# A change to a kernel

A Trainium2 kernel in raw Bass. Each change is traced through the code before it is run; then its result is given, and at the end why.

## The inputs

The reference program's inputs, by name, type and shape:

~~~text
L0_attn_x: float32 [8, 1024, 128]
L0_attn_Wq: float32 [128, 128]
L0_attn_bq: float32 [128]
L0_attn_Wk: float32 [128, 128]
L0_attn_bk: float32 [128]
L0_attn_Wv: float32 [128, 128]
L0_attn_bv: float32 [128]
L0_attn_Wo: float32 [128, 128]
L0_attn_bo: float32 [128]
L0_ffn_Wg: float32 [8, 128]
L0_ffn_W1: float32 [8, 512, 128]
L0_ffn_b1: float32 [8, 512]
L0_ffn_Wo: float32 [128, 256]
L0_ffn_bo: float32 [128]
L1_attn_Wq: float32 [128, 128]
L1_attn_bq: float32 [128]
L1_attn_Wk: float32 [128, 128]
L1_attn_bk: float32 [128]
L1_attn_Wv: float32 [128, 128]
L1_attn_bv: float32 [128]
L1_attn_Wo: float32 [128, 128]
L1_attn_norm_w: float32 [8]
L1_ffn_shared_w1: float32 [512, 128]
L1_ffn_shared_b1: float32 [512]
L1_ffn_shared_w2: float32 [128, 512]
L1_ffn_shared_b2: float32 [128]
L1_ffn_router_w: float32 [8, 128]
L1_ffn_router_b: float32 [8]
L1_ffn_spec_w1: float32 [8, 512, 128]
L1_ffn_spec_b1: float32 [8, 512]
L1_ffn_spec_w2: float32 [8, 128, 512]
L1_ffn_spec_b2: float32 [8, 128]
~~~

## The kernel

This version passes the check below. Parts that the changes do not touch are left out, as marked.

~~~python
import itertools
from contextlib import ExitStack
import concourse.bass as bass
from concourse import mybir
from concourse.alu_op_type import AluOpType as ALU
P = 128
D = 128
SEQS, SEQ = 8, 1024
TOKENS = SEQS * SEQ
T = SEQ // P
H, DH = 16, 8
E = 8
FF = 512
ROWS = 256
UNROLL = 4
REGION = TOKENS + ROWS
ROUTED = 2 * TOKENS // ROWS + E
# ... lines 18 to 21 left out
DUMMY = E * REGION
X1_SHARED = DUMMY + ROWS
XW = D + 2
YROWS = 2 * TOKENS
NDIFF = 5
C_IDENT, C_BLOCK, C_PREFIX, C_STATE = 0, 128, 256, 384
C_SHIFT = C_STATE + NDIFF * 32
C_HEAD = C_SHIFT + 4 * 128
# ... lines 30 to 34 left out
C_JOB = C_SIN + T * DH
C_TOKEN = C_JOB + ROUTED
C_PAD = C_TOKEN + TOKENS // P
JOBS = (ROUTED, ROUTED + SHARED)
NC_COLS = C_PAD + ROWS // P
R_QKV0, R_O0, R_QKV1, R_GATE = 0, 384, 512, 896
NR_COLS = R_GATE + E
EPS = 1e-5
def program(nc, x_in, consts, bias_row, w_attn0, w_attn1, w_gate, w_out0, w_exp0, w_exp1, b_out0, b_out1,
            norm_w, out, xs, ys):
    fp32, bf16, i32 = mybir.dt.float32, mybir.dt.bfloat16, mybir.dt.int32
    f32r = mybir.dt.float32r
    ACT, AX = mybir.ActivationFunctionType, mybir.AxisListType
    def flat(a):
        return a.rearrange("p a d -> p (a d)")
    def at(i, n):
        return slice(i, i + n) if isinstance(i, int) else bass.DynSlice(i, n)
    with ExitStack() as ctx:
        def sb(name, shape, dt=fp32):
            return ctx.enter_context(nc.sbuf_tensor(name, shape, dt))
        def sem(name):
            return ctx.enter_context(nc.semaphore(name))
        X = sb("X", [P, SEQS * T, D])
        K = sb("K", [P, NC_COLS])
        WA = [sb(f"WA{n}", [P, 4 * D]) for n in range(2)]
        WG = [sb(f"WG{n}", [P, E]) for n in range(2)]
# ... lines 61 to 63 left out
        ones16 = sb("ones16", [P, P], bf16)
        gains = sb("gains", [P, T * SEQS, 2])
        carry = [sb(f"carry{n}", [P, E]) for n in range(2)]
# ... lines 67 to 72 left out
        ident = K[:, C_IDENT:C_IDENT + P]
        block = K[:, C_BLOCK:C_BLOCK + P]
        xn = sb("xn", [P, T, D])
        xnT = sb("xnT", [P, T * P])
        qk = sb("qk", [P, T, 2 * D])
# ... lines 78 to 84 stand in the diff
        rs = sb("rs", [P, 3, 2 * T])
        mx = sb("mx", [P, 2, 2 * H])
        den = sb("den", [P, T, H])
# ... lines 88 to 94 stand in the diff
        stds = sb("stds", [P, 2, 2])
        bn1 = sb("bn1", [P, 2, 6])
        bn2 = sb("bn2", [P, 2, 6])
# ... lines 98 to 134 left out
        banks = [ctx.enter_context(nc.psum_tensor(f"bank{n}", [P, 512], fp32)) for n in range(8)]
# ... lines 136 to 144 left out
        def s(name):
            if name not in S:
                S[name] = sem(name)
# ... lines 148 to 155 stand in the diff
                     "a1_p a1_mask2 a1_sums a1_scopy a1_idx2 "
                     "a1_scat0 a1_scat1 a1_scat2 a1_scat3 a1_scat4 a1_scat5 a1_scat6 a1_scat7 "
# ... lines 158 to 160 left out
        for n in range(2):
            for name in "table pads".split():
                s(f"{name}{n}")
            for name in ("xt cols h sig act y ysb st", "xt cols h act y ysb st")[n].split():
                for u in range(2):
                    s(f"b{n}_{name}{u}")
            for m in range(UNROLL):
                for name in "x w spot".split():
                    s(f"b{n}_{name}{m}")
# ... lines 170 to 188 stand in the diff
            word, n = words[eng is not nc.vector], next(spots)
            eng.wait_ge(signal, value)
            eng.tensor_tensor(word[:, n:n + 1], word[:, 0:1], word[:, 0:1], ALU.add)
        LAST = (JOBS[0] // UNROLL - 1, JOBS[1] // UNROLL - 1)
        LEAD = (0, AHEAD // UNROLL)
        TAIL = JOBS[1] // UNROLL - BEHIND // UNROLL
        def every_group(eng, n, run):
# ... lines 196 to 200 left out
            else:
                run(1)
                with eng.Fori(2, TAIL) as i:
                    run(i)
                for i in range(TAIL, LAST[1] + 1):
                    run(i)
        def natural(n, i):
# ... lines 208 to 217 stand in the diff
            return (i, m + 1) if m + 1 < UNROLL else (i + 1, 0)
        def before(i, m):
            return (i, m - 1) if m > 0 else (i - 1, UNROLL - 1)
        def wait_earlier(eng, signal, value):
            if not isinstance(value, int) or value > 0:
                eng.wait_ge(signal, value)
# ... lines 224 to 237 left out
        def need(eng, signal, i, n, each=1, more=0):
            value = each * (T * i + n) + more
            wait_earlier(eng, signal, min(value, each * TOKENS // P) if isinstance(value, int) else value)
        def need_apart(eng, signal, i, n, each=1):
            value = each * (T * i + n)
            if not isinstance(value, int):
                wait_apart(eng, signal, value, settle=False)
            elif value > 0:
                eng.wait_ge(signal, value)
# ... lines 247 to 263 stand in the diff
            v.tensor_reduce(lr[:, 0, :], gates, AX.X, ALU.max)
            v.drain()
            v.tensor_tensor(tmp, gates, spread(lr[:, 0, :]), ALU.subtract).then_inc(dmax, 1)
            beside(0)
            v.wait_ge(p_ready, i + 1)
            v.tensor_reduce(lr[:, 1, :], prob, AX.X, ALU.add)
            v.scalar_tensor_tensor(tmp, prob, 1.0, rank, ALU.is_equal, ALU.mult)
            v.drain()
            v.tensor_reduce(lr[:, 3, :], tmp, AX.X, ALU.max)
# ... lines 273 to 279 stand in the diff
            beside(3)
            v.drain()
            v.tensor_reduce(lr[:, 2, :], pos, AX.X, ALU.max)
            beside(4)
# ... lines 284 to 301 left out
            v.tensor_tensor(mask16[:, :, :], hot1, hot2, ALU.add).then_inc(mask, 1)
            beside(9)
            v.drain()
            beside(10)
# ... lines 306 to 315 stand in the diff
            v.drain()
            v.tensor_reduce(lr[:, 4, :], hot1, AX.X, ALU.add)
# ... lines 318 to 327 stand in the diff
        def make_table(v, n):
            cnt, til, cum, gap = (lr[:, k, :] for k in range(4))
            whole = lr[:, 4, :].bitcast(i32)
            jobs = K[0:1, C_JOB:C_JOB + ROUTED]
# ... lines 332 to 359 left out
            v.tensor_tensor(table[n][:, :], jw[:, 2, :], jw[:, 0, :], ALU.add).then_inc(s(f"table{n}"), 1)
# ... lines 361 to 365 left out
        tiles = range(T)
        @block_.sync
        def _(sp):
            def load_x(b):
                sp.dma_start(X[:, T * b:T * (b + 1), :], x_in[b * SEQ:(b + 1) * SEQ, :]
                             .rearrange("(t p) d -> p t d", p=P)).then_inc(s("a0_x"), 16)
# ... lines 372 to 374 left out
            sp.dma_start(K[:, :], consts).then_inc(s("const_in"), 16)
            sp.dma_start(WA[0][:, :], w_attn0).then_inc(s("w_in"), 16)
            sp.dma_start(WA[1][:, :], w_attn1).then_inc(s("w_in"), 16)
            for n in range(2):
                sp.dma_start(WG[n][:, :], w_gate[n]).then_inc(s("w_in"), 16)
# ... lines 380 to 387 left out
            for b in range(1, SEQS):
                sp.wait_ge(s("a0_x"), 16 * b)
# ... lines 390 to 403 left out
            def load_rows(n, i, m, row):
# ... lines 405 to 408 left out
                own = slice(1, D + 1) if natural(n, i) else slice(0, XW)
# ... lines 410 to 433 left out
            def body(i):
                def step(r, stage):
                    def load_got(i, t):
                        need(sp, s("a1_ln1"), i, t - T + 1)
                        sp.dma_start(got[:, t, :, :].rearrange("p c d -> p (c d)"),
                                     ys[0][at(2 * (SEQ * i + P * t), 2 * P), :].rearrange("(p c) d -> p (c d)", c=2))\
                            .then_inc(s(f"got{t}"), 16)
                    def store(i, t):
                        need(sp, s("a1_ln2"), i, t + 1)
                        sp.dma_start(xs[1][at(X1_SHARED + SEQ * i + P * t, P), 1:D + 1], xn2[:, t, 1:D + 1])\
                            .then_inc(s(f"a1_nat{t % 4}"), 16)
                    stage(8, load_got)
                    stage(-3, store)
                stream(i, step)
            each_body(sp, body)
            sp.wait_ge(s("setup_done"), 1)
            for m in range(4):
                sp.wait_ge(s(f"a1_nat{m}"), 16 * SEQS * T // 4)
# ... lines 452 to 469 left out
            def store_pair(p):
                sp.wait_ge(s("c_sum"), p + 1)
                sp.dma_start(out[ROWS * p:ROWS * (p + 1), :].rearrange("(t p) d -> p t d", p=P),
                             X[:, 2 * p:2 * p + 2, :]).then_inc(s("c_store"), 16)
            brought = stored = 0
            for step in range(BEHIND):
# ... lines 476 to 479 left out
                else:
                    done = pairs_done(step - 4)
# ... lines 482 to 493 left out
        def _(g):
            g.memset(vpad[:, :, :, :].rearrange("p t g c -> p (t g c)"), 0.0)
            g.memset(words[1][:, :], 0.0)
            g.memset(pads[:, :, :], 0.0)
            g.drain()
# ... lines 499 to 510 stand in the diff
                        return
                    for m in range(UNROLL):
                        u = m % 2
                        wait_apart(g, s(f"b{n}_ysb{u}"), use(i, m) + 1, settle=(m == 0))
                        for a_ in range(ROWS // P):
                            g.indirect_dma_start(ys[n], bass.IndirectOffsetOnAxis(spot[m][:, a_:a_ + 1], 0),
# ... lines 517 to 525 stand in the diff
            def body(i):
                def step(r, stage):
                    def causal(i, t):
                        need_apart(g, s("a1_sqr"), i, t + 1)
                        all_scores = score[:, t % 2, :, :, :].rearrange("p a b c -> p (a b) c")
                        g.affine_select(out=all_scores, in_=all_scores, compare_op=ALU.is_ge, fill=0.0, base=0,
                                        pattern=[[0, H], [1, P]], channel_multiplier=-1)\
                            .then_inc(s("a1_mask"), 1)
                    def scatter_tile(i, t):
                        need_apart(g, s("a1_idx2"), i, t + 1)
                        g.tensor_copy(xn2[:, t, 0:1], K[:, at(C_TOKEN + T * i + t, 1)])
                        g.drain()
                        for c in range(2):
                            g.indirect_dma_start(xs[1], bass.IndirectOffsetOnAxis(idx[:, t, c:c + 1], 0),
                                                 xn2[:, t, 0:XW], None).then_inc(s(f"a1_scat{t}"), 16)
                    stage(0, causal)
                    stage(-8, scatter_tile)
                stream(i, step)
# ... lines 544 to 546 left out
        def _(a):
            def experts(n):
                def act_group(i):
                    for m in range(UNROLL):
                        k, u = use(i, m), m % 2
                        for half in range(2):
# ... lines 553 to 555 left out
                            a.wait_ge(s(f"b{n}_h{u}"), 2 * k + half + 1)
# ... lines 557 to 560 left out
                            for c in range(2):
                                cc = 2 * half + c
                                bias = WT[m][:, FF + cc:FF + cc + 1]
                                if n == 0:
                                    last_ = a.activation(SG[u][:, c, :], hp[:, c, :], ACT.Sigmoid, bias=bias)
                                else:
# ... lines 567 to 597 stand in the diff
                return a.activation(dst, src, ACT.Copy)
            def body(i):
                def step(r, stage):
                    def roots():
                        if not isinstance(i, int) or 0 <= T * i + r + 7 < TOKENS // P + 9:
# ... lines 603 to 646 left out
                    def copy_split(side):
                        def work(i, t):
                            need(a, s("a1_splitT_ps"), i, t, 2, side + 1)
                            for hh in range(4 if side == 0 else 0):
                                rows = slice(32 * hh, 32 * hh + 32)
# ... lines 652 to 683 left out
            a.activation(gains[:, :, 1], behind[:, :], ACT.Exp).then_inc(s("a1_p"), 1)
            experts(1)
        @block_.vector
        def _(v):
# ... lines 688 to 710 left out
            v.tensor_copy(prefix16[:, :], K[:, C_PREFIX:C_PREFIX + P]).then_inc(s("setup_done"), 1)
# ... lines 712 to 717 left out
            for c in range(2):
                v.tensor_tensor(rS[:, :, :, c], sin[:, :, :, c],
                                ws[:, :, 1 - c].unsqueeze(1).broadcast_to([P, T, 4]), ALU.mult)
            v.wait_ge(s("bias_rows"), 48)
# ... lines 722 to 791 stand in the diff
                    else:
# ... lines 793 to 811 stand in the diff
                    v.wait_ge(s(f"b{n}_y{u}"), k + 1)
                    sent = min(k - 2 * LEAD[n], JOBS[0] // 2) if isinstance(k, int) else k - 2 * LEAD[n]
# ... lines 814 to 818 left out
                    if natural(n, i):
                        pair = UNROLL * i + m if i < LEAD[n] else AHEAD + UNROLL * (i - TAIL) + m
                        rows = X[:, 2 * pair:2 * pair + 2, :]
                        v.drain()
                        v.tensor_tensor(rows, rows, YT[u][:, :, :], ALU.add)
                def aim(i, m):
# ... lines 825 to 827 left out
                    v.scalar_tensor_tensor(spot[m][:, :], XT[m][:, :, D + 1], WT[m][:, (FF + 4, 2 * FF + 4)[n]:(FF + 5, 2 * FF + 5)[n]],
                                           XT[m][:, :, 0], ALU.not_equal, ALU.add).then_inc(s(f"b{n}_spot{m}"), 1)
                def gate(i, m):
# ... lines 831 to 834 left out
                    for c in range(2):
                        last = v.scalar_tensor_tensor(HT[u][:, c, :], hp[:, c, :], WT[m][:, FF + c:FF + c + 1],
# ... lines 837 to 868 left out
            def scale_gains():
                v.wait_ge(s("a1_p"), 1)
                odds, first = gains[:, :, 1], gains[:, :, 0]
# ... lines 872 to 876 left out
            def add_routed(p):
                v.wait_ge(s(f"got{p % 8}"), 16 * (SEQS + p // 8 + 1))
                v.drain()
                for c in range(2):
                    for a_ in range(2):
                        t = 2 * p + a_
                        done = v.scalar_tensor_tensor(X[:, t, :], got_pair(p)[:, a_, c, :], gains[:, t, c:c + 1], X[:, t, :],
# ... lines 884 to 898 left out
            def body(i):
                def step(r, stage):
# ... lines 901 to 908 left out
                    def add_expert(c):
                        def work(i, t):
# ... lines 911 to 915 left out
                    def stats1(i, t):
                        v.bn_stats(bn1[:, t % 2, :], row(i, t))
# ... lines 918 to 941 left out
                    def turn(i, t):
# ... lines 943 to 971 left out
                    def low(i, t):
                        need(v, s("a1_high"), i, t + 1)
                        for side in range(2):
                            if side == 0:
                                dst, hi = split[:, 0, :, 1:4:2, :], split[:, 0, :, 0:3:2, :]
                            else:
                                dst, hi = split[:, 1, :, 2:4, :], split[:, 1, :, 0:2, :]
                            x = heads_of(qk[:, t, D * side:D * side + D]).unsqueeze(2).broadcast_to([P, H, 2, DH])
                            last = v.tensor_tensor(dst, x, hi, ALU.subtract)
# ... lines 981 to 989 left out
                    def add_attention(i, t):
                        need(v, s("a1_o"), i, t + 1)
                        v.tensor_tensor(row(i, t), row(i, t), banks[6][:, P:2 * P], ALU.add)\
                            .then_inc(s("a1_x1"), 1)
                    def stats2(i, t):
                        v.bn_stats(bn2[:, t % 2, :], row(i, t))
# ... lines 996 to 1040 left out
                def normalise2(i, t):
                    wait_earlier(v, s(f"a1_nat{t % 4}"), 16 * (2 * i + t // 4))
                    wait_earlier(v, s(f"a1_scat{t}"), 32 * i)
                    v.tensor_scalar(xn2[:, t, 1:D + 1], flat(X[:, at(T * i + t, 1), :]), moments[:, (t + 1) % 2, 1, 0:1],
                                    recs[:, 0, 1:2],
                                    ALU.subtract, ALU.mult).then_inc(s("a1_ln2"), 1)
# ... lines 1047 to 1070 left out
                def keep_rows(i, t):
                    wait_earlier(v, s(f"a1_scat{t}"), 32 * i)
                    v.tensor_copy(idx[:, t, :], rows1[:, :]).then_inc(s("a1_idx2"), 1)
                stream(i, step)
            each_body(v, body)
            make_table(v, 1)
# ... lines 1077 to 1094 stand in the diff
                for t in range(T - 1):
                    pe.matmul(pos[:, t + 1:T, :], ones16[:, :],
# ... lines 1097 to 1103 stand in the diff
                def flip(i, m):
                    k, u = use(i, m), m % 2
                    pe.wait_ge(s(f"b{n}_x{m}"), 16 * (i + 1))
# ... lines 1107 to 1133 left out
                def pe_group(i):
                    first, last = (isinstance(i, int) and i == at_ for at_ in (0, LAST[n]))
# ... lines 1136 to 1144 left out
                        down(i, UNROLL - 1)
                every_group(pe, n, pe_group)
            pe.wait_ge(s("const_in"), 16)
# ... lines 1148 to 1205 stand in the diff
                    def scores(i, t):
                        need(pe, s("a1_splitT"), i, t + 1, 2)
# ... lines 1208 to 1217 left out
                    def mix(i, t):
# ... lines 1219 to 1228 left out
                        for d in range(NDIFF if t > 0 else 0):
                            for g in range(4):
                                own = slice(32 * g, 32 * g + 32)
# ... lines 1232 to 1259 left out
                    def project(i, t):
# ... lines 1261 to 1265 left out
                    def flip_x1(i, t):
                        need(pe, s("a1_ln1"), i, t + 1)
                        need(pe, s("a1_sqr"), i, t - 4)
                        pe.transpose(banks[2][:, 0:P], xn[:, t, :], ident).then_inc(s("a1_t1"), 1)
# ... lines 1270 to 1317 left out
def constants():
# ... lines 1319 to 1331 left out
    def rows(a):
# ... lines 1333 to 1342 left out
def kernel(**inputs):
# ... lines 1344 to 1381 left out
    xs = [nc.dram_tensor(f"xs{n}", (DUMMY + ROWS + n * TOKENS, XW), fp32, kind="Internal").ap() for n in range(2)]
# ... lines 1383 to 1386 left out
~~~

## The check

Each version is built for the chip and then run in the instruction-level simulator with its race detector on. The run must end, and the outputs must be finite and agree with the reference within bounds. A version can fail by a data race, a semaphore race, a deadlock, NaN or inf, wrong values, a read of memory that it has not written, or a refusal by the build. The simulator fills memory that was never written with NaN and refuses most reads of bytes that still belong to an earlier tile. The race detector takes semaphore waits and drains, with what follows from them, as order. Queue order serves between TensorE's matmuls and transposes, except in the row-tile case below; on another engine it does not order a compute instruction's write after an earlier compute instruction's read, whatever the distance. It also counts as data races, when nothing orders them, two engines on one PSUM bank and 32-partition quadrant, reads included; two matmuls from different row tiles of one tiling mode into one bank and quadrant; and two Pool instructions in which different Q7 cores both read or both write the same 16 partitions, the cores being counted from each operand's start partition. A wait on an engine's compute instruction covers its earlier compute instructions. Most reads of SBUF or PSUM bytes last written under another tensor's name are refused, padding included.

## Change 1, to the kernel above

~~~diff
--- before.py
+++ after.py
@@ -78,7 +78,7 @@
         val = sb("val", [P, T, D + 1])
         qT = sb("qT", [P, T * P])
         y = sb("y", [P, T, D])
-        xn2 = sb("xn2", [P, T, XW + 1])
+        xn2 = sb("xn2", [P, 2 * T, XW + 1])
         kvm = sb("kvm", [P, D + H])
         stats = sb("stats", [P, 2 * T, 6])
         mv = sb("mv", [P, 2 * T, 2])
@@ -88,7 +88,7 @@
         lg = sb("lg", [P, 6, T, E])
         lr = sb("lr", [P, 8, T])
         mask16 = sb("mask16", [P, T, E], bf16)
-        idx = sb("idx", [P, T, 2], i32)
+        idx = sb("idx", [P, 2 * T, 2], i32)
         gcur = sb("gcur", [P, T, 2])
         got = sb("got", [P, T, 2, D])
         moments = sb("moments", [P, 2, 2, 2])
@@ -148,8 +148,8 @@
             return S[name]
         for name in ("const_in w_in bias_in bias_split bias_rows setup_done zeroed "
                      "a0_x a0_ln1 a0_t1 a0_xT a0_qkv a0_qsub a0_v a0_exp a0_t2 a0_qT a0_kv a0_kvm "
-                     "a0_num a0_y a0_t3 a0_yT a0_o a0_x1 a0_ln2 a0_t4 a0_x2T a0_gate a0_dmax "
-                     "a0_p a0_mask a0_pre a0_idx a0_scat "
+                     "a0_num a0_y a0_t3 a0_yT a0_o a0_ln2 a0_t4 a0_x2T a0_gate a0_dmax "
+                     "a0_p a0_mask a0_pre a0_idx a0_scat0 a0_scat1 "
                      "a1_mv a1_std a1_ln1 a1_t1 a1_xT a1_qkv a1_qv a1_hsum a1_hstd a1_rope a1_high a1_plain "
                      "a1_qT a1_ph a1_feat a1_split a1_splitT_ps a1_splitT a1_prod a1_qk a1_sqr a1_mask a1_z "
                      "a1_zT a1_st a1_state a1_o a1_x1 a1_var2 a1_ln2 a1_t4 a1_x2T a1_gate a1_gcopy "
@@ -170,19 +170,6 @@
         words = [sb(f"word{n}", [1, 128]) for n in range(2)]
         spots = itertools.count(1)
         block_ = ctx.enter_context(nc.Block())
-        def rsqrt(v, work):
-            r, a, t = work[:, 0], work[:, 1], work[:, 2]
-            v.tensor_scalar(r.bitcast(i32), a.bitcast(i32), 1, None, ALU.logical_shift_right)
-            v.drain()
-            v.tensor_scalar(r.bitcast(i32), r.bitcast(i32), -1.0, float(0x5F3759DF), ALU.mult, ALU.add)
-            for _ in range(3):
-                v.drain()
-                v.scalar_tensor_tensor(t, r, -0.5, r, ALU.mult, ALU.mult)
-                v.drain()
-                v.tensor_tensor(t, t, a, ALU.mult)
-                v.drain()
-                v.scalar_tensor_tensor(r, t, 1.5, r, ALU.add, ALU.mult)
-            v.drain()
         def wait_apart(eng, signal, value, settle=True):
             if settle:
                 eng.drain()
@@ -208,10 +195,6 @@
             return n == 1 and isinstance(i, int) and (0 <= i < LEAD[1] or i >= TAIL)
         def pairs_done(step):
             return 0 if step < 5 else min((step - 4) * PAIRS // (BEHIND - 5), AHEAD + step, PAIRS - 1)
-        def each_sequence(eng, run):
-            run(0)
-            with eng.Fori(1, SEQS) as i:
-                run(i)
         def use(i, m):
             return 2 * i + m // 2
         def after(i, m):
@@ -247,17 +230,15 @@
         def values_of(t):
             return vpad[:, t, :, :].rearrange("p g (h c) -> p g h c", c=40)[:, :, :, 0:DH]
         def scattered(n):
-            return [(s("a0_scat"), 32 * T)] if n == 0 else [(s(f"a1_scat{t}"), 32) for t in tiles]
-        def each_pair(eng, body):
-            body(-1, False, True)
-            body(0, True, True)
-            with eng.Fori(1, SEQS - 1) as i:
-                body(i, True, True)
-            body(SEQS - 1, True, False)
+            return [(s(f"a0_scat{u}"), 16 * T) for u in range(2)] if n == 0 else [(s(f"a1_scat{t}"), 32) for t in tiles]
+        def passes(body):
+            for i in range(-2, SEQS + 1):
+                body(i, i + 2 < SEQS, 0 <= i + 1 < SEQS, 0 <= i < SEQS, 0 <= i - 1 < SEQS)
         def spread(a):
             return a.unsqueeze(2).broadcast_to([P, T, E])
         rank = K[:, C_RANK:C_RANK + E].unsqueeze(1).broadcast_to([P, T, E])
         def routing(v, i, gates, beside):
+            turn = T * (i % 2)
             dmax, p_ready, mask, pre, idx_ready = (s(f"a0_{k}") for k in ("dmax", "p", "mask", "pre", "idx"))
             prob, hot1, hot2, pos, tmp = (lg[:, k] for k in range(5))
             v.wait_ge(s("a0_gate"), i + 1)
@@ -273,7 +254,7 @@
             beside(1)
             v.drain()
             v.tensor_tensor(hot1, rank, spread(lr[:, 3, :]), ALU.is_equal)
-            v.tensor_copy(xn2[:, :, D + 1], lr[:, 3, :])
+            v.tensor_copy(xn2[:, turn:turn + T, D + 1], lr[:, 3, :])
             beside(2)
             v.drain()
             v.scalar_tensor_tensor(pos, hot1, -2.0, prob, ALU.mult, ALU.add)
@@ -306,10 +287,10 @@
             v.drain()
             beside(11)
             v.wait_ge(pre, i + 1)
-            v.tensor_tensor(pos, banks[7][:, 256:256 + T * E].rearrange("p (t e) -> p t e", e=E),
+            v.tensor_tensor(pos, banks[6][:, 352:352 + T * E].rearrange("p (t e) -> p t e", e=E),
                             carry[0][:, :].unsqueeze(1).broadcast_to([P, T, E]), ALU.add)
             v.drain()
-            v.tensor_tensor(carry[0][:, :], carry[0][:, :], banks[7][:, 320:320 + E], ALU.add)
+            v.tensor_tensor(carry[0][:, :], carry[0][:, :], banks[6][:, 416:416 + E], ALU.add)
             v.tensor_tensor(hot1, hot1, pos, ALU.mult)
             v.tensor_tensor(hot2, hot2, pos, ALU.mult)
             beside(12)
@@ -318,10 +299,8 @@
             v.tensor_reduce(lr[:, 5, :], hot2, AX.X, ALU.add)
             beside(13)
             v.drain()
-            for signal, count in scattered(0):
-                wait_earlier(v, signal, count * i)
-            v.tensor_copy(idx[:, :, 0], lr[:, 4, :])
-            v.tensor_copy(idx[:, :, 1], lr[:, 5, :]).then_inc(idx_ready, 1)
+            v.tensor_copy(idx[:, turn:turn + T, 0], lr[:, 4, :])
+            v.tensor_copy(idx[:, turn:turn + T, 1], lr[:, 5, :]).then_inc(idx_ready, 1)
             beside(14)
             v.drain()
             beside(15)
@@ -499,12 +478,12 @@
             g.wait_ge(s("const_in"), 16)
             g.tensor_copy(pads[:, :, 0], K[:, C_PAD:C_PAD + ROWS // P]).then_inc(s("zeroed"), 1)
             g.drain()
-            def scatter(n, i, ready):
-                wait_apart(g, ready, i + 1)
-                for t in tiles:
+            def scatter(i):
+                g.wait_ge(s("a0_idx"), i + 1)
+                for t in range(T * (i % 2), T * (i % 2) + T):
                     for c in range(2):
-                        g.indirect_dma_start(xs[n], bass.IndirectOffsetOnAxis(idx[:, t, c:c + 1], 0),
-                                             xn2[:, t, 0:XW], None).then_inc(s(f"a{n}_scat"), 16)
+                        g.indirect_dma_start(xs[0], bass.IndirectOffsetOnAxis(idx[:, t, c:c + 1], 0),
+                                             xn2[:, t, 0:XW], None).then_inc(s(f"a0_scat{i % 2}"), 16)
             def send_all(n):
                 def send_group(i):
                     if natural(n, i):
@@ -517,9 +496,8 @@
                                                  YT[u][:, a_, :], None, bounds_check=2 * TOKENS - 1,
                                                  oob_is_err=False).then_inc(s(f"b{n}_st{u}"), 16)
                 every_group(g, n, send_group)
-            def sequence(i):
-                scatter(0, i, s("a0_idx"))
-            each_sequence(g, sequence)
+            for i in range(SEQS):
+                scatter(i)
             g.memset(queriesT[:, :, :, :].rearrange("p g h c -> p (g h c)").bitcast(fp32), 0.0)\
                 .then_inc(s("zeroed"), 1)
             send_all(0)
@@ -567,31 +545,31 @@
                                     last_ = a.activation(HT[u][:, cc, :], hp[:, c, :], ACT.Gelu_apprx_tanh, bias=bias)
                             last_.then_inc(s(f"b{n}_{'sig' if n == 0 else 'act'}{u}"), 1)
                 every_group(a, n, act_group)
-            def evac_pair(src, dst, wait, i, done, per=2):
-                for half in range(2):
-                    a.wait_ge(wait, per * i + half + 1)
-                    a.activation(dst[:, 512 * half:512 * (half + 1)], banks[src + half][:, :], ACT.Copy)\
-                        .then_inc(done, 1)
-            def body(i, back, front):
-                if back:
-                    evac_pair(0, qT, s("a0_t3"), i, s("a0_yT"))
-                    evac_pair(0, qT, s("a0_t4"), i, s("a0_x2T"))
-                if front:
-                    evac_pair(5, xnT, s("a0_t1"), i + 1, s("a0_xT"))
-                if back:
-                    a.wait_ge(s("a0_dmax"), i + 1)
+            def evac(half, dst, wait, i, done):
+                a.wait_ge(wait, 2 * i + half + 1)
+                a.activation(dst[:, 512 * half:512 * (half + 1)], banks[2 + half][:, :], ACT.Copy).then_inc(done, 1)
+            def body(i, norm, project, attend, route):
+                f = i + 1
+                if project:
+                    for half in range(2):
+                        evac(half, xnT, s("a0_t1"), f, s("a0_xT"))
+                if route:
+                    for half in range(2):
+                        evac(half, qT, s("a0_t4"), i - 1, s("a0_x2T"))
+                    a.wait_ge(s("a0_dmax"), i)
                     a.activation(lg[:, 0], lg[:, 4], ACT.Exp).then_inc(s("a0_p"), 1)
-                if front:
-                    f = i + 1
-                    for t in tiles:
+                for t in tiles:
+                    if project:
                         a.wait_ge(s("a0_qsub"), T * f + t + 1)
-                        a.activation(val[:, t, 0:D], banks[2 + t % 2][:, 2 * D:3 * D], ACT.Copy)\
+                        a.activation(val[:, t, 0:D], banks[t % 2][:, 2 * D:3 * D], ACT.Copy)\
                             .then_inc(s("a0_v"), 1)
-                        if t % 4 == 3:
-                            a.activation(qk[:, t - 3:t + 1, :], qk[:, t - 3:t + 1, :], ACT.Exp)\
-                                .then_inc(s("a0_exp"), 1)
-                    evac_pair(0, qT, s("a0_t2"), f, s("a0_qT"))
-            each_pair(a, body)
+                    if attend and t < 2:
+                        evac(t, qT, s("a0_t3"), i, s("a0_yT"))
+                    if project and t % 4 == 3:
+                        a.activation(qk[:, t - 3:t + 1, :], qk[:, t - 3:t + 1, :], ACT.Exp)\
+                            .then_inc(s("a0_exp"), 1)
+                        evac(t // 4, qT, s("a0_t2"), f, s("a0_qT"))
+            passes(body)
             experts(0)
             a.wait_ge(s("zeroed"), 2)
             def copy(dst, src):
@@ -722,70 +700,54 @@
             v.wait_ge(s("zeroed"), 1)
             v.drain()
             heads = "p (h d) -> p h d"
-            def body(i, back, front):
-                f = i + 1
-                if back:
-                    nums = [banks[b][:, :].rearrange("p (a c) -> p a c", a=2) for b in (5, 6, 2, 3)]
-                    for half in range(2):
-                        pairs = (2 * half, 2 * half + 1)
-                        for c in pairs:
-                            v.wait_ge(s("a0_num"), (T // 2) * i + c + 1)
-                            v.tensor_scalar(den[:, 2 * c:2 * c + 2, :], nums[c][:, :, D:D + H], 1e-6, None, ALU.add)
-                        v.drain()
-                        own = slice(4 * half, 4 * half + 4)
-                        v.reciprocal(den[:, own, :], den[:, own, :])
-                        v.drain()
-                        for c in pairs:
-                            v.tensor_tensor(y[:, 2 * c:2 * c + 2, :].rearrange("p a (h d) -> p a h d", d=DH),
-                                            nums[c][:, :, 0:D].rearrange("p a (h d) -> p a h d", d=DH),
-                                            den[:, 2 * c:2 * c + 2, :].unsqueeze(3).broadcast_to([P, 2, H, DH]),
-                                            ALU.mult).then_inc(s("a0_y"), 1)
-                if front:
-                    wait_apart(v, s("a0_x"), 16 * f + 16)
+            def body(i, norm, project, attend, route):
+                f, g2 = i + 1, i + 2
+                nums = [banks[4 + c][:, 0:2 * (D + H)].rearrange("p (a c) -> p a c", a=2) for c in range(4)]
+                def denominators(half):
+                    for c in (2 * half, 2 * half + 1):
+                        v.wait_ge(s("a0_num"), (T // 2) * i + c + 1)
+                        v.tensor_scalar(den[:, 2 * c:2 * c + 2, :], nums[c][:, :, D:D + H], 1e-6, None, ALU.add)
+                def invert(half):
+                    own = slice(4 * half, 4 * half + 4)
+                    v.reciprocal(den[:, own, :], den[:, own, :])
+                def quotients(half):
+                    for c in (2 * half, 2 * half + 1):
+                        v.tensor_tensor(y[:, 2 * c:2 * c + 2, :].rearrange("p a (h d) -> p a h d", d=DH),
+                                        nums[c][:, :, 0:D].rearrange("p a (h d) -> p a h d", d=DH),
+                                        den[:, 2 * c:2 * c + 2, :].unsqueeze(3).broadcast_to([P, 2, H, DH]),
+                                        ALU.mult).then_inc(s("a0_y"), 1)
+                def add_attention(half):
+                    v.wait_ge(s("a0_o"), 2 * i + half + 1)
+                    rows = X[:, T * i + 4 * half:T * i + 4 * half + 4, :]
+                    v.tensor_tensor(rows, rows, banks[4 + half][:, :].rearrange("p (a d) -> p a d", a=4), ALU.add)
+                def stats2(half):
+                    for t in range(4 * half, 4 * half + 4):
+                        v.bn_stats(stats[:, T + t, :], X[:, T * i + t, :])
+                def stats1():
+                    v.wait_ge(s("a0_x"), 16 * g2 + 16)
                     for t in tiles:
-                        v.bn_stats(stats[:, t, :], flat(X[:, at(T * f + t, 1), :]))
-                    v.drain()
-                    for t in tiles:
+                        v.bn_stats(stats[:, t, :], X[:, T * g2 + t, :])
+                def moments_of(first):
+                    for t in range(first, first + T):
                         v.bn_aggr(mv[:, t, :], stats[:, t, :])
-                if back:
-                    for half in range(2):
-                        v.wait_ge(s("a0_o"), 2 * i + half + 1)
-                        rows = X[:, at(T * i + 4 * half, 4), :]
-                        last = v.tensor_tensor(rows, rows,
-                                               banks[2 + half][:, :].rearrange("p (a d) -> p a d", a=4), ALU.add)
-                        if half == 1:
-                            last.then_inc(s("a0_x1"), 1)
-                        v.drain()
-                        for t in range(4 * half, 4 * half + 4):
-                            v.bn_stats(stats[:, T + t, :], flat(X[:, at(T * i + t, 1), :]))
-                    v.drain()
-                    for t in range(T, 2 * T):
-                        v.bn_aggr(mv[:, t, :], stats[:, t, :])
-                v.drain()
-                own = slice(0 if front else T, 2 * T if back else T)
-                v.tensor_scalar(rs[:, 1, own], mv[:, own, 1], EPS, None, ALU.add)
-                v.drain()
-                rsqrt(v, rs[:, :, own])
-                if back:
-                    if not isinstance(i, int) or i > 0:
-                        wait_apart(v, s("a0_scat"), 16 * 2 * T * i)
-                    v.tensor_copy(xn2[:, :, 0], K[:, at(C_TOKEN + T * i, T)])
-                    for t in tiles:
-                        last = v.tensor_scalar(xn2[:, t, 1:D + 1], flat(X[:, at(T * i + t, 1), :]), mv[:, T + t, 0:1],
-                                               rs[:, 0, T + t:T + t + 1], ALU.subtract, ALU.mult)
-                        if t % 4 == 3:
-                            last.then_inc(s("a0_ln2"), 1)
-                if front:
-                    for t in tiles:
-                        last = v.tensor_scalar(xn[:, t, :], flat(X[:, at(T * f + t, 1), :]), mv[:, t, 0:1],
-                                               rs[:, 0, t:t + 1], ALU.subtract, ALU.mult)
-                        if t % 4 == 3:
-                            last.then_inc(s("a0_ln1"), 1)
+                own = slice(0 if norm else T, 2 * T if attend else T)
+                def root(k):
+                    r, a_, t_ = rs[:, 0, own], rs[:, 1, own], rs[:, 2, own]
+                    if k == 0:
+                        v.tensor_scalar(a_, mv[:, own, 1], EPS, None, ALU.add)
+                    elif k == 1:
+                        v.tensor_scalar(r.bitcast(i32), a_.bitcast(i32), 1, None, ALU.logical_shift_right)
+                    elif k == 2:
+                        v.tensor_scalar(r.bitcast(i32), r.bitcast(i32), -1.0, float(0x5F3759DF), ALU.mult, ALU.add)
+                    elif k % 3 == 0:
+                        v.scalar_tensor_tensor(t_, r, -0.5, r, ALU.mult, ALU.mult)
+                    elif k % 3 == 1:
+                        v.tensor_tensor(t_, t_, a_, ALU.mult)
+                    else:
+                        v.scalar_tensor_tensor(r, t_, 1.5, r, ALU.add, ALU.mult)
                 def less_maximum(k):
                     t = k // 2
-                    if not front:
-                        return
-                    src = banks[2 + t % 2][:, 0:2 * D].rearrange(heads, d=DH)
+                    src = banks[t % 2][:, 0:2 * D].rearrange(heads, d=DH)
                     if k % 2 == 0:
                         v.wait_ge(s("a0_qkv"), T * f + t + 1)
                         v.tensor_reduce(mx[:, t % 2, :], src, AX.X, ALU.max)
@@ -793,19 +755,55 @@
                         v.tensor_tensor(qk[:, t, :].rearrange(heads, d=DH), src,
                                         mx[:, t % 2, :].unsqueeze(2).broadcast_to([P, 2 * H, DH]), ALU.subtract)\
                             .then_inc(s("a0_qsub"), 1)
-                if back:
-                    routing(v, i, banks[7][:, 0:T * E].rearrange("p (t e) -> p t e", e=E), less_maximum)
+                attention = {0: lambda: denominators(0), 1: lambda: invert(0), 2: lambda: (quotients(0), denominators(1)),
+                             3: lambda: invert(1), 4: lambda: quotients(1), 6: lambda: add_attention(0),
+                             7: lambda: stats2(0), 8: lambda: add_attention(1), 9: lambda: stats2(1),
+                             10: lambda: moments_of(T)}
+                def beside(k):
+                    if project:
+                        less_maximum(k)
+                    if attend and k in attention:
+                        attention[k]()
+                    if norm and k == 5:
+                        moments_of(0)
+                    if (norm or attend) and k >= 11:
+                        root(k - 11)
+                if attend:
+                    v.wait_ge(s("a0_kv"), i + 1)
+                    v.tensor_tensor(kvm[:, 0:D], banks[7][:, 288:288 + D], block, ALU.mult)
+                    v.tensor_scalar(kvm[:, D:D + H], K[:, C_HEAD:C_HEAD + H], banks[7][:, 288 + D:288 + D + 1], None,
+                                    ALU.mult).then_inc(s("a0_kvm"), 1)
+                if norm:
+                    stats1()
+                v.drain()
+                if route:
+                    routing(v, i - 1, banks[6][:, 288:288 + T * E].rearrange("p (t e) -> p t e", e=E), beside)
                 else:
                     for k in range(2 * T):
-                        less_maximum(k)
+                        beside(k)
                         v.drain()
-                if front:
-                    v.wait_ge(s("a0_kv"), f + 1)
-                    v.tensor_tensor(kvm[:, 0:D], banks[4][:, 0:D], block, ALU.mult)
-                    v.tensor_scalar(kvm[:, D:D + H], K[:, C_HEAD:C_HEAD + H], banks[4][:, D:D + 1], None, ALU.mult)\
-                        .then_inc(s("a0_kvm"), 1)
+                for k in range(5, 12):
+                    if norm or attend:
+                        root(k)
+                        v.drain()
+                if norm:
+                    for t in tiles:
+                        last = v.tensor_scalar(xn[:, t, :], X[:, T * g2 + t, :], mv[:, t, 0:1],
+                                               rs[:, 0, t:t + 1], ALU.subtract, ALU.mult)
+                        if t % 4 == 3:
+                            last.then_inc(s("a0_ln1"), 1)
+                if attend:
+                    turn = T * (i % 2)
+                    if i >= 2:
+                        v.wait_ge(s(f"a0_scat{i % 2}"), 32 * T * (i // 2))
+                    v.tensor_copy(xn2[:, turn:turn + T, 0], K[:, C_TOKEN + T * i:C_TOKEN + T * i + T])
+                    for t in tiles:
+                        last = v.tensor_scalar(xn2[:, turn + t, 1:D + 1], X[:, T * i + t, :], mv[:, T + t, 0:1],
+                                               rs[:, 0, T + t:T + t + 1], ALU.subtract, ALU.mult)
+                        if t % 4 == 3:
+                            last.then_inc(s("a0_ln2"), 1)
                 v.drain()
-            each_pair(v, body)
+            passes(body)
             def experts(n):
                 def finish(i, m):
                     k, u = use(i, m), m % 2
@@ -1077,18 +1075,16 @@
             experts(1)
         @block_.tensor
         def _(pe):
-            def transposes(src, bank0, i, per, ready, done, halves=range(2)):
-                for half in halves:
-                    pe.wait_ge(ready, per * i + per * (half + 1) // 2)
-                    for t in range(4):
-                        last = pe.transpose(banks[bank0 + half][:, P * t:P * (t + 1)], src(4 * half + t), ident)
-                    last.then_inc(done, 1)
+            def transposes(src, half, done):
+                for t in range(4):
+                    last = pe.transpose(banks[2 + half][:, P * t:P * (t + 1)], src(4 * half + t), ident)
+                last.then_inc(done, 1)
             def biased(dst, lhsT, rhs, col, n):
                 pe.matmul(dst, ones3[:, :], brow[:, col:col + n], start=True, stop=False)
                 return pe.matmul(dst, lhsT, rhs, start=False, stop=True)
             def routing_sums(i):
                 pe.wait_ge(s("a0_mask"), i + 1)
-                pos = banks[7][:, 256:256 + T * E].rearrange("p (t e) -> p t e", e=E)
+                pos = banks[6][:, 352:352 + T * E].rearrange("p (t e) -> p t e", e=E)
                 for t in tiles:
                     pe.matmul(pos[:, t, :], prefix16[:, :], mask16[:, t, :], start=(t == 0), stop=False,
                               skip_group_check=True)
@@ -1097,7 +1093,7 @@
                               mask16[:, t, :].unsqueeze(1).broadcast_to([P, T - 1 - t, E]),
                               start=False, stop=(t == T - 2), skip_group_check=True)
                 for t in tiles:
-                    last = pe.matmul(banks[7][:, 320:320 + E], ones16[:, :], mask16[:, t, :],
+                    last = pe.matmul(banks[6][:, 416:416 + E], ones16[:, :], mask16[:, t, :],
                                      start=(t == 0), stop=(t == T - 1), skip_group_check=True)
                 last.then_inc(s("a0_pre"), 1)
             def experts(n):
@@ -1148,58 +1144,94 @@
             pe.wait_ge(s("w_in"), 16 * 7)
             pe.wait_ge(s("bias_rows"), 48)
             pe.wait_ge(s("setup_done"), 1)
-            def body(i, back, front):
+            def body(i, norm, project, attend, route):
                 f = i + 1
-                if back:
-                    pe.wait_ge(s("a0_kvm"), i + 1)
-                    for c, b in enumerate((5, 6, 2, 3)):
-                        if c % 2 == 0:
-                            pe.wait_ge(s("a0_qT"), 2 * i + c // 2 + 1)
-                        for t in range(2):
-                            last = pe.matmul(banks[b][:, 256 * t:256 * t + D + H],
-                                             qT[:, P * (2 * c + t):P * (2 * c + t + 1)], kvm[:, :],
-                                             start=True, stop=True)
-                        last.then_inc(s("a0_num"), 1)
-                    transposes(lambda t: y[:, t, :], 0, i, T // 2, s("a0_y"), s("a0_t3"))
-                    for half in range(2):
-                        pe.wait_ge(s("a0_yT"), 2 * i + half + 1)
-                        for t in range(4):
-                            k = 4 * half + t
-                            last = biased(banks[2 + half][:, D * t:D * (t + 1)], qT[:, P * k:P * (k + 1)],
-                                          WA[0][:, 3 * D:4 * D], R_O0, D)
-                        last.then_inc(s("a0_o"), 1)
-                    transposes(lambda t: xn2[:, t, 1:D + 1], 0, i, 2, s("a0_ln2"), s("a0_t4"))
-                if front:
-                    transposes(lambda t: xn[:, t, :], 5, f, 2, s("a0_ln1"), s("a0_t1"))
-                if back:
-                    for t in tiles:
-                        if t % 4 == 0:
-                            pe.wait_ge(s("a0_x2T"), 2 * i + t // 4 + 1)
-                        last = pe.matmul(banks[7][:, E * t:E * (t + 1)], qT[:, P * t:P * (t + 1)], WG[0][:, :],
-                                         start=True, stop=True)
-                    last.then_inc(s("a0_gate"), 1)
-                if not front:
-                    routing_sums(i)
-                    return
-                pe.wait_ge(s("a0_xT"), 2 * f + 2)
-                for t in tiles:
+                def project_tile(t):
+                    if not project:
+                        return
+                    if t == 0:
+                        pe.wait_ge(s("a0_xT"), 2 * f + 1)
+                    elif t == 4:
+                        pe.wait_ge(s("a0_xT"), 2 * f + 2)
                     if t >= 2:
                         pe.wait_ge(s("a0_qsub"), T * f + t - 1)
                         pe.wait_ge(s("a0_v"), T * f + t - 1)
-                    biased(banks[2 + t % 2][:, 0:3 * D], xnT[:, P * t:P * (t + 1)], WA[0][:, 0:3 * D],
+                    biased(banks[t % 2][:, 0:3 * D], xnT[:, P * t:P * (t + 1)], WA[0][:, 0:3 * D],
                            R_QKV0, 3 * D).then_inc(s("a0_qkv"), 1)
-                    if back and t == 5:
-                        routing_sums(i)
-                for half in range(2):
+                def flip_y(half):
+                    if attend:
+                        pe.wait_ge(s("a0_y"), (T // 2) * i + 2 * half + 2)
+                        transposes(lambda t: y[:, t, :], half, s("a0_t3"))
+                def output(half):
+                    if not attend:
+                        return
+                    pe.wait_ge(s("a0_yT"), 2 * i + half + 1)
+                    for t in range(4):
+                        k = 4 * half + t
+                        last = biased(banks[4 + half][:, D * t:D * (t + 1)], qT[:, P * k:P * (k + 1)],
+                                      WA[0][:, 3 * D:4 * D], R_O0, D)
+                    last.then_inc(s("a0_o"), 1)
+                def keys_values(half):
+                    if not project:
+                        return
                     pe.wait_ge(s("a0_exp"), 2 * f + half + 1)
                     pe.wait_ge(s("a0_v"), T * f + 4 * half + 4)
                     for t in range(4 * half, 4 * half + 4):
-                        last = pe.matmul(banks[4][:, 0:D + 1], qk[:, t, D:2 * D], val[:, t, :],
-                                         start=(t == 0), stop=(t == T - 1))
+                        last = pe.matmul(banks[7][:, 288:288 + D + 1], qk[:, t, D:2 * D], val[:, t, :],
+                                         start=(t == 0), stop=(t == T - 1), skip_group_check=True)
                     if half == 1:
                         last.then_inc(s("a0_kv"), 1)
-                    transposes(lambda t: qk[:, t, 0:D], 0, f, 2, s("a0_exp"), s("a0_t2"), [half])
-            each_pair(pe, body)
+                    if attend:
+                        pe.wait_ge(s("a0_yT"), 2 * i + half + 1)
+                    else:
+                        pe.wait_ge(s("a0_xT"), 2 * f + half + 1)
+                    transposes(lambda t: qk[:, t, 0:D], half, s("a0_t2"))
+                if project:
+                    for half in range(2):
+                        pe.wait_ge(s("a0_ln1"), 2 * f + half + 1)
+                        if f > 0:
+                            pe.wait_ge(s("a0_qT"), 2 * i + half + 1)
+                        transposes(lambda t: xn[:, t, :], half, s("a0_t1"))
+                if attend:
+                    pe.wait_ge(s("a0_kvm"), i + 1)
+                    pe.wait_ge(s("a0_qT"), 2 * i + 2)
+                    for c in range(4):
+                        for t in range(2):
+                            last = pe.matmul(banks[4 + c][:, (D + H) * t:(D + H) * (t + 1)],
+                                             qT[:, P * (2 * c + t):P * (2 * c + t + 1)], kvm[:, :],
+                                             start=True, stop=True, skip_group_check=True)
+                        last.then_inc(s("a0_num"), 1)
+                if route:
+                    turn = T * ((i - 1) % 2)
+                    for half in range(2):
+                        pe.wait_ge(s("a0_ln2"), 2 * (i - 1) + half + 1)
+                        if project:
+                            pe.wait_ge(s("a0_xT"), 2 * f + half + 1)
+                        elif attend:
+                            pe.wait_ge(s("a0_qT"), 2 * i + half + 1)
+                        transposes(lambda t: xn2[:, turn + t, 1:D + 1], half, s("a0_t4"))
+                    for t in tiles:
+                        if t % 4 == 0:
+                            pe.wait_ge(s("a0_x2T"), 2 * (i - 1) + t // 4 + 1)
+                        last = pe.matmul(banks[6][:, 288 + E * t:288 + E * (t + 1)], qT[:, P * t:P * (t + 1)],
+                                         WG[0][:, :], start=True, stop=True, skip_group_check=True)
+                    last.then_inc(s("a0_gate"), 1)
+                project_tile(0)
+                project_tile(1)
+                flip_y(0)
+                project_tile(2)
+                flip_y(1)
+                output(0)
+                project_tile(3)
+                output(1)
+                project_tile(4)
+                if route:
+                    routing_sums(i - 1)
+                keys_values(0)
+                for t in range(5, T):
+                    project_tile(t)
+                keys_values(1)
+            passes(body)
             experts(0)
             def body(i):
                 def step(r, stage):
~~~

### Trace

1. The diff, in order.
- xn2 and idx double to 2*T rows.
- Semaphore a0_x1 goes; a0_scat splits into a0_scat0 and a0_scat1.
- rsqrt and each_sequence go; each_pair becomes passes, i = -2..8, with flags norm, project, attend, route.
- routing uses `turn`; gates, pos and sums move to bank 6, columns 288, 352 and 416; the scatter wait leaves routing.
- Pool scatter is unrolled over halves of xn2 and idx.
- ACT evacuates all transposes from banks 2 and 3.
- DVE moves attention, moments and root steps into beside(k), then runs `for k in range(5, 12)`.
- PE: QKV in banks 0/1, transposes in 2/3, numerators in 4 to 7, output in 4/5, kv in bank 7 at 288.

2. xn2 and idx halves. Pass i waits `a0_scat{i % 2}` for 32*T*(i//2). One scatter posts 16 DMAs of 16, which is 256 = 32*8. At i=2 the wait is 256, so scatter(0) has finished; at i=7 it is 768, covering sequences 1, 3 and 5. idx for sequence i is written a pass later, in routing, after that wait. The two parities have separate semaphores, so increments of different sequences do not mix between neighbours. The Skill's warning about two in-flight DMAs sharing a count does not bite, since each wait is for every DMA of that parity so far. Closed.

3. Column fit. A numerator bank holds 2*(128+16) = 288 columns. Bank 6 then has gates 288..351, pos 352..415, sums 416..423. Bank 7 has kv 288..416. All lie below 512. Closed.

4. Do `start=True` flags break an open group? The Trainium skill's PSUM page says first_mm clears the written bits of the whole bank in the quadrants written. The kv group in bank 7 opens in keys_values(0) and ends in keys_values(1); between them PE writes only banks 0 to 3. Numerators in bank 7 come earlier in the pass. In bank 6, routing_sums is issued without a break: pos starts once, and the sum group starts after pos ends. Closed.

5. Bank 6 across engines. DVE reads numerators at beside(2) and beside(4). Could gate matmuls still be writing? routing first waits `a0_gate`, i, posted by the last gate matmul. Could routing_sums write while quotients(1) reads? PE waits `a0_mask`, posted just before beside(9), hence after beside(4). The next pass's numerators wait a0_kvm, posted after the routing reads. At i=8, gates wait a0_ln2, posted at the end of pass 7. Closed.

6. Bank 7: kv writes against quotients(1). keys_values(0) waits a0_exp 2f+1; ACT posts it after `a0_qsub` for tile 3, which is beside(7). Closed. Banks 4 and 5: output waits a0_yT, after t3, after a0_y 4i+2, after quotients(0). Closed.

7. Bank 3 at i=0, without route: flip_y(1) overwrites the t1 transpose before project_tile(4) waits a0_xT 2f+2. project_tile(2), earlier on PE, waits a0_v T*f+1. ACT posts that after both xT evacuations, so the evacuation is covered. Closed by that wait.

8. Cycle test, middle pass. beside(4) needs tile 2; project_tile(2) needs flip_y(0), which needs beside(2). beside(8) needs tile 4, which needs output(1), yT half 1 (ACT t=1) and y from beside(4). beside(10) needs tile 5, which needs keys_values(0), exp (qsub at beside(7)) and mask, before beside(9). No cycle appears. Whether any left-out line waits a0_x1 is not shown.

9. qT reuse. nums read before t4 is posted; gates read before t3; output reads before t2. ACT waits on each later PE post before it overwrites. Closed.

10. DVE root chain. root(k) writes r for k=1, 2, 5, 8, 11 and t_ for the multiplies: k=3 writes t_, k=4 is `v.tensor_tensor(t_, t_, a_, ALU.mult)`, k=5 is `v.scalar_tensor_tensor(r, t_, 1.5, r, ALU.add, ALU.mult)`. beside(11..15) issues root(0..4). Drains between them in routing: after beside(11) `v.wait_ge(pre...)`, pos and `v.drain()`; before beside(13) the line `v.drain()`; after 13 a drain; after 14 a drain. So root(0) to root(4) are separated.

11. What separates root(4) from root(5)? In routing the last lines are `beside(14)`, `v.drain()`, `beside(15)`; old line 327 is beside(15), and make_table's def follows. beside(15) runs less_maximum(15) first and root(4) last. The caller then enters `for k in range(5, 12): if norm or attend: root(k); v.drain()`, where the drain follows root(k). So root(5) directly follows root(4), reading t_ in rs[:, 2, own] just written, with no drain or wait. In the else branch each `beside(k)` is followed by `v.drain()`, so i=-2..0 are safe. For i=1..7, route is true and attend is true, so the adjacency occurs.

12. Does DVE order it? The Vector page of the Trainium skill says the pipeline flush does not make a same-engine read-after-write safe without a semaphore and records stale tails. The check takes order from waits and drains. In the old body a drain followed every rsqrt step, and nothing dependent on beside(15) came next, so routing needed no trailing drain then.

13. Remaining DVE places. stats2(1) at 9 and moments_of(T) at 10 have a drain between; stats1 is followed by a drain; root(11) is drained before xn is written. den is drained at 1, 2, 3 and 4. Sums at the ends agree.

14. Forecast: step 11's unordered write and read of rs[:, 2] occurs on every schedule from pass i=1, before any output could be compared. A data race should be reported first; nothing else found competes.

Verdict before the run: it fails with a data race (chance of passing: 5 in 100).

### Result

The version failed with a data race.

~~~text
RaceCondition: Single-core race (core 0)
READ(rs) without proper synchronization with prior op WRITE(rs) which is DVE instruction #292, but this READ is only synchronized with DVE instructions through #290.
Prior Instruction I-4653 : DVE TensorTensor out=[dt.float32@rs_set+32:[[48, 128], [1, 16]]] in=[dt.float32@rs_set+32:[[48, 128], [1, 16]], dt.float32@rs_set+16:[[48, 128], [1, 16]]] op=AluOpType.mult 
Current Instruction I-4654 : DVE TensorScalarPtr out=[dt.float32@rs_set:[[48, 128], [1, 16]]] in=[dt.float32@rs_set+32:[[48, 128], [1, 16]], 1.5, dt.float32@rs_set:[[48, 128], [1, 16]]] op0=AluOpType.add reverse0=False op1=AluOpType.mult reverse1=False apply_transpose=False is_tensor_scalar_addr=False is_scalar_tensor_tensor=True is_tensor_tensor_scan=False negate_second_output=False 
~~~

## Trying a fix

Step 11 found this. DVE #292, I-4653, is root(4) from beside(15), writing rs_set+32; I-4654 is root(5), reading it while synchronized only through #290. The repair can supply a drain after routing returns, as the else branch already has after its last beside(k).

~~~diff
--- before.py
+++ after.py
@@ -779,4 +779,5 @@
                 if route:
                     routing(v, i - 1, banks[6][:, 288:288 + T * E].rearrange("p (t e) -> p t e", e=E), beside)
+                    v.drain()
                 else:
                     for k in range(2 * T):
~~~

The drain stands between root(4) and root(5) in every pass with route set; the later roots already have one each. It allocates nothing, adds no semaphore count and waits on no other engine, so it brings no deadlock. The remaining risk is a second fault that the first race hid, likely in the left-out lines that use idx or xn2 in the second layer. Bank and semaphore orders recounted from printed lines hold, so a pass is expected. Chance of passing: 87 in 100.

The patched version passed the check.

The run confirms that the added drain closes the race and that the check finds no further fault; the patched version was not run on a chip. The patch cures the fault, keeps the change whole, and shows no other place to mend. "in every pass with route set" is false at i = 8: `norm` and `attend` are both false there, no root runs, and the drain separates nothing.

## Why change 1 failed

The deciding rule, in the check and on the Trainium skill's VectorE page, is that queue order does not make a read-after-write between two VectorE compute instructions safe. No op intervenes here, so a chip would likely be harmed too (not run). Before the change a drain stood between all steps of `rsqrt`, and only `less_maximum` hung on `beside(15)`.

The trace in hindsight. Step 11 decided it, by following `beside(15)` into the caller's loop. Steps 10 and 12 supplied the root indices and the ordering rule.

Recounted: 16 DMAs of 16 give 256; the wait at i = 7 is 768; 2*(128+16) = 288; `route` and `attend` coincide for i = 1 to 7.

Step 8 left open whether a left-out line waits on the removed `a0_x1`. The patched version keeps the left-out lines, adds one drain and passes, so that doubt is settled for the check, as are the bank, scatter and cycle suspicions in steps 2 to 9. Step 13's "Sums at the ends agree" gives no count.

To carry over. When a chain of dependent VectorE steps is split between a helper's interleaving callback and a loop after the helper, check for a drain, or a wait that covers the callback's last step, at the seam between that step and the loop's first, for each branch that leads to the loop.
